# A change to a kernel

A Trainium2 kernel in raw Bass. Each change is traced through the code before it is run; then its result is given, and at the end why.

## The inputs

From the reference program:

~~~python
kernel_name = 'mk_xattn_seq_d1_seqx_r2_f32fa6'
~~~

The reference program's inputs, by name, type and shape:

~~~text
x: float32 [2, 2048, 640]
ctx_768: float32 [2, 128, 384]
L0_xattn_Wq: float32 [640, 640]
L0_xattn_Wk: float32 [384, 640]
L0_xattn_Wv: float32 [384, 640]
L0_xattn_Wq_ca: float32 [4, 640]
L0_xattn_Wk_ca: float32 [384, 640]
L0_xattn_Wv_ca: float32 [384, 640]
L0_xattn_Wout: float32 [640, 640]
L0_xattn_b_out: float32 [640]
~~~

## The kernel

This version passes the check below. Parts that the changes do not touch are left out, as marked.

~~~python
import numpy as np
import concourse.bass as bass
from concourse import mybir
from contextlib import ExitStack
F32, F32R = mybir.dt.float32, mybir.dt.float32r
ALU, ACT, AX = mybir.AluOpType, mybir.ActivationFunctionType, mybir.AxisListType
P = 128
B, S, H = 2, 2048, 640
NH, D = 8, 80
CAD = 384
NT = 4
NK = P - NT
SCALE = float(D) ** -0.5
TILES = S // P
KT = H // P
CT = CAD // P
SETS, R = 2, 4
SW = R * NK
BANK = 512
SLOTS = 32
HALF = H // 2
CHUNKS = TILES // 2
ES = 2 * R
AHEAD = 6
UNITS = CT * NH // 2
HALVES = (range(UNITS // 2), range(UNITS // 2, UNITS))
VW_ORDER = [14, 15] + list(range(14))
RAW_AT = 2 * -(-KT * SETS * R * P // (2 * NH * NK))
RELOADS = 16 * (1 + KT)
MXB = CHUNKS * UNITS
def gather_pairs():
    index = np.linspace(0, CAD - 1, S).astype(np.int64)
    assert (index == (np.arange(S) * (CAD - 1)) // (S - 1)).all()
    return [(i, c) for i in range(TILES)
            for c in range(index[i * P] // P, index[i * P + P - 1] // P + 1)]
def build(nc, x, ctx_in, wq, wk, wv, wqca, wkca, wvca, wout, bout, out):
    pairs = gather_pairs()
    ctx = ExitStack()
    with ctx:
        def sb(name, shape, dt=F32):
            return ctx.enter_context(nc.sbuf_tensor(name, shape, dt))
        def sem(name):
            return ctx.enter_context(nc.semaphore(name))
# ... lines 44 to 60 left out
        as_ = sb("as_", [P, CT, NH, SLOTS])
        aT = sb("aT", [P, SETS, CAD], F32R)
        gk = sb("gk", [P, 4, P], F32R)
        mpart = sb("mpart", [P, CHUNKS, CT * NH])
        mraw = sb("mraw", [P, CT, NH])
# ... lines 66 to 74 left out
        with nc.sbuf_tensor("ex", [P, TILES, NH, NK], F32) as ex:
            pass
        with (nc.sbuf_tensor("wq_in", [P, KT, H], F32) as wq_in, nc.sbuf_tensor("wkv_in", [P, 4, CT, H], F32) as wkv_in,
              nc.sbuf_tensor("ctx_tok", [P, B, CAD], F32) as ctx_tok, nc.sbuf_tensor("ctxT", [P, CT, B, P], F32) as ctxT,
              nc.sbuf_tensor("ones_row", [1, P], F32) as ones_row, nc.sbuf_tensor("wqca_in", [NT, H], F32) as wqca_in):
            pass
        with nc.sbuf_tensor("raws", [P, B, KT * SETS, R, P], F32) as raws:
            raw, raw_next = raws[:, 0], raws[:, 1]
        reserve_ex = sb("reserve_ex", [P, TILES * NH * NK])
        with nc.sbuf_tensor("hs1", [P, CT, NH, D], F32) as hs1:
            pass
        xT_hi = sb("xT_hi", [P, 2, KT, P], F32R)
        xT_lo = sb("xT_lo", [P, 2, KT, P], F32R)
        with nc.sbuf_tensor("kT", [P, NH, B, P], F32) as kT, nc.sbuf_tensor("vT_next", [D, NH, P], F32) as vT_next:
            pass
        with nc.sbuf_tensor("gT", [P, SETS, S], F32R) as gT:
            with nc.sbuf_tensor("aTm", [P, R, CAD], F32R) as aTm:
                pass
            with nc.sbuf_tensor("e", [P, ES, CAD], F32) as e:
                pass
        with nc.sbuf_tensor("ns0", [D + 1, R, CAD], F32) as ns0, nc.sbuf_tensor("ns1", [D + 1, R, CAD], F32) as ns1:
            pass
        with nc.sbuf_tensor("hs1T", [P, CT, KT, P], F32) as hs1T:
            pass
        probs = sb("probs", [P, 2, NH, P])
        pT_hi = sb("pT_hi", [P, 2, NH, P], F32R)
        pT_lo = sb("pT_lo", [P, 2, NH, P], F32R)
        res = sb("res", [P, 2, H])
        PS = ctx.enter_context(nc.psum_tensor("PS", [P, 8, BANK], F32))
        def flat(first, banks=2):
            return PS[:, first:first + banks, :].rearrange("p b n -> p (b n)")
        def scores_of(u):
            return PS[:, 4 + 2 * u:6 + 2 * u, :]
        def g_of(u):
            return scores_of(u)[:, :, SW:SW + R * NT].rearrange("p s (r t) -> p s r t", r=R)
        assert ES * CAD + 4 * R * (D + 1) <= 14 * HALF
        def e_half(half):
            return half[:, 0:ES * CAD].rearrange("p (r n) -> p r n", r=ES)
        def xb_half(half):
            return half[:, ES * CAD:ES * CAD + 4 * R * (D + 1)].rearrange("p (k n) -> p k n", k=4)
        def mm(half):
            return half[:, :].rearrange("p (k s n) -> p k s n", k=KT, s=SETS)
        def vw(half):
            return half[:, :].rearrange("p (h f n) -> p h f n", h=NH, f=2)
        def raw_ps_of(n, half):
            return PS[:, 2 * (n % 4) + half, :].rearrange("p (r b k) -> p b r k", r=R // 2, b=B)
        def raw_to(n, half):
            return raws[:, :, n, half * R // 2:(half + 1) * R // 2, :]
        def nsum_of(h):
            return (ns0, ns1)[h // R][:, h % R, :]
        def p2x_bank(i):
            return 2 if i < 2 else 5
        def vw_bank(n):
            return (4 if VW_ORDER.index(n) < 2 else 6) + n % 2
        raw_kept = nc.dram_tensor("raw_kept", (P, KT * SETS, R, P), F32, kind="Internal").ap()
        vT_kept = nc.dram_tensor("vT_kept", (D, NH, P), F32, kind="Internal").ap()
        sel_made, mask_made, gs_set = sem("sel_made"), sem("mask_made"), sem("gs_set")
        ident0, ident_made = sem("ident0"), sem("ident_made")
        wca_ps, wca_made = sem("wca_ps"), sem("wca_made")
        ctx_in_s, wkv_in_s, wq_in_s, wout_in_s = sem("ctx_loaded"), [sem("wk_loaded"), sem("wv_loaded")], [sem("wq_loaded0"), sem("wq_loaded1")], sem("wout_loaded")
# ... lines 135 to 142 left out
        sc_ps, top_made, negmax_made, exp_made = sem("sc_ps"), sem("top_made"), sem("negmax_made"), sem("exp_made")
        gs_hi, gs_made, gT_ps, gT_made = sem("gs_hi"), sem("gs_made"), sem("gT_ps"), sem("gT_made")
        rinv_made = sem("rinv_made")
        vw_ps, vwh_made, vwl_made = sem("vw_ps"), sem("vwh_made"), sem("vwl_made")
        aT_ps, aT_made = sem("aT_ps"), sem("aT_made")
        mx_ps, mx_made, asm_hi, asm_made = sem("mx_ps"), sem("mx_made"), sem("asm_hi"), sem("asm_made")
# ... lines 149 to 154 left out
        mpart_made = sem("mpart_made")
        nsa_made, nsd_made = sem("nsa_made"), sem("nsd_made")
        gk_made, sT_ps, e_made, pv_done, eh3_made = sem("gk_made"), sem("sT_ps"), sem("e_made"), sem("pv_done"), sem("eh3_made")
# ... lines 158 to 180 left out
            def load_x(b, i, u):
                sp.dma_start(xin[:, u, :], x_rows[bass.ds(i * P + b * S, P), :]).then_inc(x_in[u], 16)
# ... lines 183 to 197 left out
                    def load_xb(kt, k):
                        sp.dma_start(xb[:, k, :, 0:D], x_rows[bass.ds(kt * P + b * S, P), s * R * D:(s + 1) * R * D]
                                     .rearrange("p (r d) -> p r d", r=R)).then_inc(xb_in[k], 16)
# ... lines 201 to 215 left out
                def store(i, u):
                    sp.wait_ge(res_made, i + (b * TILES + 2))
                    sp.dma_start(out_rows[bass.ds(i * P + b * S, P), :], res[:, u, :]).then_inc(stored[u], 16)
                def store_and_load(steps):
                    with steps as ni:
                        i = ni * 2
                        for u in range(2):
                            store(i + u, u)
                            load_x(b, i + (u + 2), u)
# ... lines 225 to 239 left out
        def _(pool):
# ... lines 241 to 256 left out
            for n, (i, c) in enumerate(pairs):
                base = (CAD - 1) * P * i - (S - 1) * P * c
                nc.gpsimd.affine_select(out=sel[:, n, :], in_=sel[:, n, :], compare_op=ALU.is_ge, fill=0.0, base=base,
                                        pattern=[[CAD - 1, P]], channel_multiplier=-(S - 1)).then_inc(sel_made, 1)
            pool.wait_ge(sel_made, 1 + len(pairs))
            for n, (i, c) in enumerate(pairs):
# ... lines 263 to 266 left out
            with pool.Fori(0, B) as b:
                def key_stack(s, kt, k):
                    nc.gpsimd.tensor_tensor(gk[:, k, :], gT[:, s, bass.ds(kt * P, P)].bitcast(F32),
                                            one[:, 0:1].broadcast_to([P, P]), ALU.mult).then_inc(gk_made, 1)
                def x_low(kt, k):
                    pool.wait_ge(xh_made, b * 2 * TILES + kt + 1)
                    nc.gpsimd.tensor_tensor(xb_half(mm_lo)[:, k, :], xb[:, k].rearrange("p r d -> p (r d)"),
                                            xb_half(mm_hi)[:, k, :].bitcast(F32), ALU.subtract).then_inc(xl_made, 1)
                def low3(kt, k):
                    at3 = k % 2 * R + R - 1
                    pool.wait_ge(eh3_made, b * 2 * TILES + kt + 1)
                    nc.gpsimd.tensor_tensor(e_half(mm_lo)[:, at3, :], e[:, at3, :], e_half(mm_hi)[:, at3, :].bitcast(F32),
                                            ALU.subtract).then_inc(elo3_made, 1)
                pool.wait_ge(wca_made, 1)
                pool.wait_ge(res_made, 1 + b * TILES)
                for s in range(SETS):
                    nc.gpsimd.tensor_tensor(mm(mm_hi)[:, :, s, SW:BANK].rearrange("p k (r t) -> p k r t", r=R), wca[:, :, s * R:(s + 1) * R, :],
                                            one[:, 0:1].unsqueeze(2).unsqueeze(3).broadcast_to([P, KT, R, NT]), ALU.mult).then_inc(mmg_hi, 1)
                pool.wait_ge(mmg_hi, b * SETS + SETS)
                for s in range(SETS):
# ... lines 287 to 294 left out
                for s in range(SETS):
                    at = s * TILES
                    def step(kt, k, first=False, last=False):
                        if not (first and s == 0 and k == 0):
                            pool.wait_ge(sT_ps, b * 128 + at * 4 + kt * 4 + 4 * k)
                        if last and k >= 1:
                            if s + 1 < SETS:
                                key_stack(s + 1, k - 1, k - 1)
                        else:
                            key_stack(s, kt + (k + 3), (k + 3) % 4)
                        if not (last and k == 3 and s + 1 == SETS):
                            x_low(kt + (at + k + 1), (k + 1) % 4)
                        low3(kt + (at + k), k)
# ... lines 308 to 316 left out
                pool.wait_ge(s2_ps, b + 1)
                def normalise(i, u, p2x_part=None):
                    nc.gpsimd.tensor_tensor(probs[:, u, :, 0:NK], ex[:, bass.ds(i, 1)].rearrange("p a h k -> p (a h) k"),
                                            rinv[:, bass.ds(i, 1), :].rearrange("p a h -> p (a h)").unsqueeze(2)
                                            .broadcast_to([P, NH, NK]), ALU.mult)
                    if p2x_part is not None:
                        pool.wait_ge(p2x_made, 2 * b + p2x_part)
                    nc.gpsimd.tensor_tensor(probs[:, u, :, NK:P], p2x[:, bass.ds(i, 1)].rearrange("p a h k -> p (a h) k"),
                                            one[:, 0:1].unsqueeze(2).broadcast_to([P, NH, NT]), ALU.mult).then_inc(probs_made, 1)
                normalise(0, 0, 1)
                normalise(1, 1, 2)
# ... lines 328 to 333 left out
        def _(act):
            act.wait_ge(rows_zero, 1)
            for h in range(NH):
                act.wait_ge(wqT_ps, h + 1)
                nc.scalar.activation(wh[0:D, h, :], flat(2 * (h % 2))[0:D, 0:H], ACT.Copy).then_inc(wqT_made, 1)
            for n in range(KT * SETS):
                act.wait_ge(raw_ps, n + 1)
                nc.scalar.activation(raw_to(n, 0), raw_ps_of(n, 0), ACT.Copy).then_inc(raw_made_a, 1)
            with act.Fori(0, B) as b:
                def xT(i, u, ring=True):
                    act.wait_ge(xT_ps, b * TILES + i + 1)
                    if ring:
                        act.wait_ge(sc_ps, b * TILES + i + (-1))
                    nc.scalar.activation(xT_hi[:, u].rearrange("p k n -> p (k n)"), flat(0)[:, 0:H],
                                         ACT.Copy).then_inc(xTh_made, 1)
                xT(0, 0, False)
                act.wait_ge(raw_made_a, KT * SETS)
                act.wait_ge(raw_made_d, KT * SETS)
                act.wait_ge(reload_in, 16 + b * RELOADS)
                act.wait_ge(res_made, 1 + b * TILES)
                def mm_high(n):
                    nc.scalar.activation(mm(mm_hi)[:, n // 2, n % 2, 0:SW].rearrange("p (r k) -> p r k", r=R),
                                         raw[:, n, :, 0:NK], ACT.Copy).then_inc(mmh_made, 1)
                def soft(i, u):
                    act.wait_ge(negmax_made, b * TILES + i + 1)
                    for h in range(NH):
                        last = nc.scalar.activation(
                            ex[:, bass.ds(i, 1), h, :].rearrange("p a k -> p (a k)"),
                            scores_of(u)[:, h // R, (h % R) * NK:(h % R + 1) * NK], ACT.Exp,
                            bias=negmax[:, u, h:h + 1], scale=SCALE, accum_out=sums[:, u, h:h + 1])
                    last.then_inc(exp_made, 1)
                def g(i):
                    act.wait_ge(gT_ps, b * TILES + i + 1)
                    nc.scalar.activation(gT[:, :, bass.ds(i * P, P)], PS[:, 1, P:P + SETS * P].rearrange("p (s n) -> p s n", s=SETS),
                                         ACT.Copy).then_inc(gT_made, 1)
                mm_high(0)
                mm_high(1)
                for n in range(2, KT * SETS):
                    mm_high(n)
                xT(1, 1, False)
                act.wait_ge(aTm_ps, b + 1)
                act.wait_ge(aTm_zero, b + 1)
                for r in range(R):
                    nc.scalar.activation(aTm[r * SLOTS:r * SLOTS + 16, r, :], PS[r * SLOTS:r * SLOTS + 16, 2, 0:CAD],
                                         ACT.Copy).then_inc(aTm_made, 1)
                act.wait_ge(kept, KT * 16)
                xT(2, 0)
                soft(0, 0)
# ... lines 382 to 392 left out
                g(TILES - 2)
                def vw_high(*ns):
                    for n in ns:
                        act.wait_ge(vw_ps, b * 2 * NH + VW_ORDER.index(n) + 1)
                        nc.scalar.activation(vw(mm_hi)[:, n // 2, n % 2, :], PS[:, vw_bank(n), 0:HALF], ACT.Copy).then_inc(vwh_made, 1)
                vw_high(14, 15)
                g(TILES - 1)
                soft(TILES - 1, 1)
                def x_high(kt, k):
                    act.wait_ge(xb_in[k], b * 128 + (kt - k) * 4 + 16)
                    nc.scalar.activation(xb_half(mm_hi)[:, k, :], xb[:, k].rearrange("p r d -> p (r d)"), ACT.Copy)\
                        .then_inc(xh_made, 1)
                x_high(0, 0)
                act.wait_ge(aT_ps, b * SETS + 1)
                nc.scalar.activation(aT[:, 0, :], PS[:, 0, 0:CAD], ACT.Copy).then_inc(aT_made, 1)
                def take_sums(s, r):
                    act.wait_ge(pv_done, b * 128 + s * 64 + (61 + r))
                    nc.scalar.activation(nsum_of(s * R + r), PS[0:D + 1, r, 0:CAD], ACT.Copy).then_inc(nsa_made, 1)
                def key_exps(kt, k, next_x=True, sums_of=None):
                    for r in range(R):
                        act.wait_ge(sT_ps, b * 128 + kt * 4 + (r + 1))
                        nc.scalar.activation(e[:, k % 2 * R + r, :], PS[:, 4 + r, 0:CAD], ACT.Exp, scale=SCALE).then_inc(e_made, 1)
                        if r == 1 and next_x:
                            x_high(kt + 1, (k + 1) % 4)
                        if sums_of is not None and r == (2, 0)[k]:
                            take_sums(sums_of, (0, 2)[k])
                    nc.scalar.activation(e_half(mm_hi)[:, k % 2 * R + R - 1, :], PS[:, 3 + R, 0:CAD], ACT.Exp, scale=SCALE)\
                        .then_inc(eh3_made, 1)
                for u in range(2):
                    act.wait_ge(stored[u], b * TILES // 2 * 16 + 16)
                for s in range(SETS):
                    at = s * TILES
                    for k in range(4):
                        key_exps(at + k, k, sums_of=(0 if s and k < 2 else None))
                    with act.Fori(1, TILES // 4 - 1) as nkt:
                        kt = nkt * 4
                        for k in range(4):
                            key_exps(kt + (at + k), k)
                    for k in range(4):
                        key_exps(at + TILES - 4 + k, k, next_x=(k < 3 or s + 1 < SETS))
                for r in (0, 2):
                    take_sums(1, r)
                def hT(c):
                    act.wait_ge(hT_ps, b * CT + c + 1)
                    nc.scalar.activation(hs1T[:, c].rearrange("p k n -> p (k n)"), flat((4, 2, 4)[c])[:, 0:H],
                                         ACT.Copy).then_inc(hT_made, 1)
                vw_high(0, 1, 2, 3)
                hT(0)
# ... lines 441 to 444 left out
                vw_high(8, 9)
                act.wait_ge(s2_made, b + 1)
                nc.scalar.activation(e2[:, :, :], s2[:, :, :], ACT.Exp, scale=SCALE).then_inc(e2_made, 1)
                vw_high(10, 11)
                def pT(i, u, ring=True):
                    act.wait_ge(pT_ps, b * TILES + i + 1)
                    if ring:
                        act.wait_ge(out_ps, b * TILES + i + (-1))
                    nc.scalar.activation(pT_hi[:, u].rearrange("p h n -> p (h n)"), flat(2 * u), ACT.Copy).then_inc(pTh_made, 1)
                pT(0, 0, False)
                vw_high(12, 13)
# ... lines 456 to 461 left out
        def _(dve):
# ... lines 463 to 470 left out
            for rows in (kT, vT):
                nc.vector.memset(rows[64:P], 0.0).then_inc(rows_zero, 1)
            nc.vector.memset(as_[:, :, :, :], 0.0).then_inc(gs_set, 1)
            nc.vector.memset(xb[:, :, :, :], 1.0).then_inc(gs_set, 1)
            nc.vector.memset(res[:, :, :], 0.0).then_inc(res_made, 1)
            nc.vector.memset(mpart[:, :, :], 0.0).then_inc(mx_made, 1)
            nc.vector.memset(mraw[:, :, :], 0.0).then_inc(mx_made, 1)
            dve.wait_ge(gs_set, 1)
            nc.vector.memset(gs[:, :, :, 16:18], 1.0).then_inc(gs_set, 1)
            dve.wait_ge(ctxT_ps, 1)
            nc.vector.tensor_copy(ctxT[:, :, :, :].rearrange("p c b n -> p (c b n)"), flat(4)[:, 0:B * CAD]).then_inc(ctxT_made, 1)
            dve.wait_ge(ctxT_made, 1)
            nc.vector.tensor_copy(caT[:, :, :, :], ctxT[:, :, :, NK:P].rearrange("p c b t -> p b c t")).then_inc(caT_made, 1)
# ... lines 484 to 491 left out
            with dve.Fori(0, B) as b:
                def xT(i, u):
                    dve.wait_ge(xTh_made, b * TILES + i + 1)
                    nc.vector.tensor_tensor(xT_lo[:, u].rearrange("p k n -> p (k n)"), flat(0)[:, 0:H],
                                            xT_hi[:, u].bitcast(F32).rearrange("p k n -> p (k n)"), ALU.subtract).then_inc(xTl_made, 1)
                xT(0, 0)
                def mm_low(n):
                    dve.wait_ge(mmh_made, b * KT * SETS + n + 1)
                    nc.vector.tensor_tensor(mm(mm_lo)[:, n // 2, n % 2, 0:SW].rearrange("p (r k) -> p r k", r=R), raw[:, n, :, 0:NK],
                                            mm(mm_hi)[:, n // 2, n % 2, 0:SW].bitcast(F32).rearrange("p (r k) -> p r k", r=R),
                                            ALU.subtract).then_inc(mml_made, 1)
                def gs_half(u, s, lo):
                    return gs[:, u, s * R:(s + 1) * R, 8 * lo:8 * lo + 8].rearrange("p r (a t) -> p r a t", a=2)
                def g_rep(u, s):
                    return g_of(u)[:, s].unsqueeze(2).broadcast_to([P, R, 2, NT])
                def soft(i, u, first=False, between=None):
                    dve.wait_ge(sc_ps, b * TILES + i + 1)
                    def maxima():
                        if not first:
                            dve.wait_ge(exp_made, b * TILES + i + (-1))
                        nc.vector.tensor_reduce(top[:, u, :].rearrange("p (s r) -> p s r", s=SETS), scores_of(u)[:, :, 0:SW].rearrange("p s (r k) -> p s r k", r=R),
                                                AX.X, ALU.max).then_inc(top_made, 1)
                    if between is None:
                        maxima()
                    if not first:
                        dve.wait_ge(gT_ps, b * TILES + i + (-1))
                    for s in range(SETS):
                        nc.vector.tensor_copy(gs_half(u, s, 0).bitcast(F32R), g_rep(u, s)).then_inc(gs_hi, 1)
                    dve.wait_ge(gs_hi, b * 2 * TILES + i * 2 + 2)
                    for s in range(SETS):
                        last = nc.vector.tensor_tensor(gs_half(u, s, 1).bitcast(F32R), g_rep(u, s), gs_half(u, s, 0), ALU.subtract)
                    last.then_inc(gs_made, 1)
                    if between is not None:
                        between()
                        maxima()
                    dve.wait_ge(top_made, b * TILES + i + 1)
                    dve.wait_ge(gs_made, b * TILES + i + 1)
                    nc.vector.tensor_scalar(negmax[:, u, :], top[:, u, :], -SCALE, None, ALU.mult).then_inc(negmax_made, 1)
                def inv(i, u):
                    dve.wait_ge(exp_made, b * TILES + i + 1)
                    nc.vector.reciprocal(rinv[:, bass.ds(i, 1), :].rearrange("p a h -> p (a h)"), sums[:, u, :]).then_inc(rinv_made, 1)
                def units(chunk, ps, banks=2):
                    for p in ps:
                        dve.wait_ge(mx_ps, b * MXB + chunk * UNITS + p + 1)
                        nc.vector.tensor_reduce(mpart[:, bass.ds(chunk, 1), 2 * p:2 * p + 2].rearrange("p a n -> p (a n)"),
                                                PS[:, 2 + p % banks, :].rearrange("p (h n) -> p h n", h=2), AX.X, ALU.max)\
                            .then_inc(mx_made, 1)
                dve.wait_ge(mx_made, 2)
                mm_low(0)
                mm_low(1)
                for n in range(2, KT * SETS):
                    mm_low(n)
                xT(1, 1)
                nc.vector.tensor_copy(wk2[:, :, :, :].rearrange("p k h t -> p (k h) t"),
                                      raw[:, :, :, NK:P].rearrange("p n r t -> p (n r) t")).then_inc(wk2_made, 1)
                nc.vector.memset(aTm[:, :, :].bitcast(F32), 0.0).then_inc(aTm_zero, 1)
                dve.wait_ge(caT_made, 1)
                dve.wait_ge(gs_set, 4)
                def as_half(c, lo):
                    return as_[:, c, :, 0:16].rearrange("p h (a l t) -> p h a l t", a=2, l=2)[:, :, :, lo, :]
                def ca(c):
                    return caT[:, bass.ds(b, 1), c, :].rearrange("p a t -> p (a t)").unsqueeze(1).unsqueeze(1)\
                        .broadcast_to([P, NH, 2, NT])
# ... lines 555 to 557 left out
                for c in range(CT):
                    nc.vector.tensor_tensor(as_half(c, 1).bitcast(F32R), ca(c), as_half(c, 0), ALU.subtract).then_inc(as_made, 1)
                xT(2, 0)
                soft(0, 0, True)
# ... lines 562 to 572 left out
                soft(TILES - 2, 0)
                units(CHUNKS - 2, range(UNITS))
                inv(TILES - 2, 0)
                def vw_low(*ns):
                    for n in ns:
                        dve.wait_ge(vwh_made, b * 2 * NH + VW_ORDER.index(n) + 1)
                        nc.vector.tensor_tensor(vw(mm_lo)[:, n // 2, n % 2, :], PS[:, vw_bank(n), 0:HALF],
                                                vw(mm_hi)[:, n // 2, n % 2, :].bitcast(F32), ALU.subtract).then_inc(vwl_made, 1)
                soft(TILES - 1, 1, between=lambda: vw_low(14, 15))
                units(CHUNKS - 1, range(UNITS), 4)
                inv(TILES - 1, 1)
                dve.wait_ge(mx_made, (b + 1) * MXB + 2)
                nc.vector.tensor_reduce(mraw[:, :, :].rearrange("p c h -> p (c h)"), mpart[:, :, :].rearrange("p k n -> p n k"),
                                        AX.X, ALU.max).then_inc(mpart_made, 1)
                dve.wait_ge(mpart_made, b + 1)
                nc.vector.tensor_scalar(as_[:, :, :, 16].bitcast(F32R), mraw[:, :, :], -1.0, None, ALU.mult).then_inc(asm_hi, 1)
                dve.wait_ge(asm_hi, b + 1)
                nc.vector.scalar_tensor_tensor(as_[:, :, :, 17].bitcast(F32R), mraw[:, :, :], -1.0, as_[:, :, :, 16],
                                               ALU.mult, ALU.subtract).then_inc(asm_made, 1)
                dve.wait_ge(aT_ps, b * SETS + SETS)
                nc.vector.tensor_copy(aT[:, 1, :], PS[:, 1, 0:CAD]).then_inc(aT_made, 1)
                def take_sums(s, r):
                    dve.wait_ge(pv_done, b * 128 + s * 64 + (61 + r))
                    nc.vector.tensor_copy(nsum_of(s * R + r), PS[0:D + 1, r, 0:CAD]).then_inc(nsd_made, 1)
                for s in range(SETS):
                    def high(kt, u, r):
                        dve.wait_ge(e_made, b * 128 + s * 64 + kt * 4 + (r + 1))
                        nc.vector.tensor_copy(e_half(mm_hi)[:, u * R + r, :], e[:, u * R + r, :]).then_inc(ehi_made, 1)
                    def low(kt, u, r):
                        dve.wait_ge(ehi_made, b * 96 + s * 48 + kt * 3 + (r + 1))
                        nc.vector.tensor_tensor(e_half(mm_lo)[:, u * R + r, :], e[:, u * R + r, :],
                                                e_half(mm_hi)[:, u * R + r, :].bitcast(F32), ALU.subtract).then_inc(elo_made, 1)
                    def exp_halves(kt, u, sums_of=None):
                        high(kt, u, 0)
                        if sums_of is not None and u == 1:
                            take_sums(sums_of, 3)
                        high(kt, u, 1)
                        low(kt, u, 0)
                        high(kt, u, 2)
                        if sums_of is not None and u == 0:
                            take_sums(sums_of, 1)
                        low(kt, u, 1)
                        low(kt, u, 2)
                    for u in range(2):
                        exp_halves(u, u, 0 if s else None)
                    with dve.Fori(1, TILES // 2) as nkt:
                        kt = nkt * 2
                        for u in range(2):
                            exp_halves(kt + u, u)
                for r in (1, 3):
                    take_sums(1, r)
                def value_rows(c):
                    at = (0, 2, 0)[c]
                    ps = PS[:, at:at + 2, 0:R * (D + 1)].rearrange("p s (r d) -> p s r d", r=R)
                    dve.wait_ge(nT_ps, b * CT + c + 1)
                    nc.vector.reciprocal(rl[:, c, :].rearrange("p (s r) -> p s r", s=SETS), ps[:, :, :, D]).then_inc(rl_made, 1)
                    dve.wait_ge(rl_made, b * CT + c + 1)
                    for s in range(SETS):
                        last = nc.vector.tensor_tensor(hs1[:, c, s * R:(s + 1) * R, :], ps[:, s, :, 0:D],
                                                       rl[:, c, s * R:(s + 1) * R].unsqueeze(2).broadcast_to([P, R, D]), ALU.mult)
                    last.then_inc(hs1_made, 1)
                vw_low(0, 1)
# ... lines 635 to 640 left out
                sc2 = PS[:, 0, 0:CT * NH * NT].rearrange("p (g t) -> p g t", t=NT)
                nc.vector.tensor_reduce(m2[:, :], sc2, AX.X, ALU.max).then_inc(m2_made, 1)
                dve.wait_ge(m2_made, b + 1)
                nc.vector.tensor_tensor(s2[:, :, :], sc2, m2[:, :].unsqueeze(2).broadcast_to([P, CT * NH, NT]), ALU.subtract).then_inc(s2_made, 1)
                dve.wait_ge(e2_made, b + 1)
                nc.vector.tensor_reduce(l2[:, :], e2[:, :, :], AX.X, ALU.add).then_inc(l2_made, 1)
                dve.wait_ge(l2_made, b + 1)
                nc.vector.reciprocal(r2[:, :], l2[:, :]).then_inc(r2_made, 1)
                dve.wait_ge(r2_made, b + 1)
                nc.vector.tensor_tensor(p2[:, :, :].rearrange("p c (h t) -> p (c h) t", t=NT), e2[:, :, :],
                                        r2[:, :].unsqueeze(2).broadcast_to([P, CT * NH, NT]), ALU.mult).then_inc(p2_made, 1)
                vw_low(10, 11)
                def pT(i, u):
                    dve.wait_ge(pTh_made, b * TILES + i + 1)
                    nc.vector.tensor_tensor(pT_lo[:, u].rearrange("p h n -> p (h n)"), flat(2 * u),
                                            pT_hi[:, u].bitcast(F32).rearrange("p h n -> p (h n)"), ALU.subtract).then_inc(pTl_made, 1)
                def take_p2x(n, i0, i1):
                    dve.wait_ge(p2x_ps, 2 * b + n + 1)
                    nc.vector.tensor_copy(p2x[:, i0:i1].rearrange("p i h t -> p (i h t)"), PS[:, p2x_bank(i0), i0 * 32:i1 * 32])\
                        .then_inc(p2x_made, 1)
                take_p2x(0, 0, 2)
                def add_x(i, u):
                    dve.wait_ge(out_ps, b * TILES + i + 1)
                    dve.wait_ge(x_in[u], b * TILES * 16 + (TILES // 2 + 1) * 16 + (i - u) * 8)
                    dve.wait_ge(stored[u], 16 + b * (TILES // 2) * 16 + (i - u) * 8)
                    nc.vector.tensor_tensor(res[:, u, :].rearrange("p (f n) -> p f n", f=2), PS[:, 4 + 2 * u:6 + 2 * u, 0:HALF],
                                            xin[:, u, :].rearrange("p (f n) -> p f n", f=2), ALU.add).then_inc(res_made, 1)
# ... lines 668 to 679 left out
        def _(pe):
# ... lines 681 to 727 left out
            pe.wait_ge(raw_made_d, KT * SETS - 1)
            with pe.Fori(0, B) as b:
                def xT(i, u, first=False):
                    pe.wait_ge(x_in[u], b * TILES * 16 + (i - u) * 8 + 16)
                    if not first:
                        pe.wait_ge(gT_made, b * TILES + i + (-2))
                    for j in range(KT):
                        last = nc.tensor.transpose(flat(0)[:, j * P:(j + 1) * P], xin[:, u, j * P:(j + 1) * P], ident[:, :])
                    last.then_inc(xT_ps, 1)
                def pair_scores(chunk, p, banks=2):
                    pe.wait_ge(mx_made, b * MXB + chunk * UNITS + max(min(p, 1) + 1, p + 3 - banks))
                    c, h = 2 * p // NH, 2 * p % NH
                    for k in range(2):
                        last = mul(PS[:, 2 + p % banks, k * 2 * P:(k + 1) * 2 * P], aTm[:, (h + k) % R, c * P:(c + 1) * P],
                                   gT[:, h // R, bass.ds(chunk * 2 * P, 2 * P)], start=True, stop=True)
                    last.then_inc(mx_ps, 1)
                def step(i, u, next_x=True, first=False, g=True, g_first=False, chunk=None, pairs=(), spaced=3, begin=False):
                    if next_x:
                        xT(i + 1, 1 - u)
                    pe.wait_ge(xTh_made if begin else xTl_made, b * TILES + i + 1)
                    if not first:
                        pe.wait_ge(exp_made, b * TILES + i + (-1))
                    done = 0
                    todo = list(pairs)
                    at = 31 - spaced * len(todo)
                    for j in range(KT):
                        if begin and j == 3:
                            xT(1, 1, True)
                        for n, (l, rr) in enumerate(((xT_hi, mm_hi), (xT_lo, mm_hi), (xT_hi, mm_lo))):
                            if begin:
                                if n == 0:
                                    pe.wait_ge(mmh_made, b * KT * SETS + (j + 1) * SETS)
                                elif n == 1:
                                    pe.wait_ge(xTl_made, b * TILES + i + 1)
                                else:
                                    pe.wait_ge(mml_made, b * KT * SETS + (j + 1) * SETS)
                                    pe.wait_ge(mmg_made, (b + 1) * SETS)
                            for s in range(SETS):
                                last = mul(scores_of(u)[:, s, :], l[:, u, j, :], mm(rr)[:, j, s, :],
                                           start=(j == 0 and n == 0), stop=(j == KT - 1 and n == 2))
                                done += 1
                                if g and done == 20:
                                    if next_x:
                                        pe.wait_ge(xTl_made, b * TILES + i + 2)
                                    g_stack(i + (-1), 1 - u, first=g_first)
                                if todo and done >= at and (done - at) % spaced == 0:
                                    pair_scores(chunk, todo.pop(0))
                    last.then_inc(sc_ps, 1)
                    assert not todo
                def g_stack(i, u, first=False):
                    if not first:
                        pe.wait_ge(gT_made, b * TILES + i)
                    pe.wait_ge(gs_made, b * TILES + i + 1)
                    for s in range(SETS):
                        last = nc.tensor.transpose(PS[:, 1, P + s * P:P + (s + 1) * P],
                                                   gs[:, u, s * R:(s + 1) * R, :].rearrange("p r n -> p (r n)"), ident[:, :])
                    last.then_inc(gT_ps, 1)
# ... lines 785 to 803 left out
                step(TILES - 1, 1, next_x=False, chunk=CHUNKS - 2, pairs=range(UNITS), spaced=2)
                def vw_product(*ns):
                    for n in ns:
                        h, f = n // 2, n % 2
                        if VW_ORDER.index(n) >= 2:
                            pe.wait_ge(vwl_made, b * 2 * NH + VW_ORDER.index(n) - 1)
                        mul(PS[:, vw_bank(n), 0:HALF], vT[:, h, :], wh[:, h, f * HALF:(f + 1) * HALF],
                            start=True, stop=True).then_inc(vw_ps, 1)
                pe.wait_ge(wout_in_s, 32)
                pe.wait_ge(reload_in, 16 + b * RELOADS)
                pe.wait_ge(exp_made, (b + 1) * TILES - 1)
                vw_product(14, 15)
                g_stack(TILES - 1, 1)
                pe.wait_ge(gT_made, (b + 1) * TILES)
                for p in range(UNITS):
                    if p == 2:
                        pe.wait_ge(vwl_made, b * 2 * NH + 2)
                    pair_scores(CHUNKS - 1, p, 4)
                pe.wait_ge(asm_made, b + 1)
                for s in range(SETS):
                    for c in range(CT):
                        last = nc.tensor.transpose(PS[:, s, c * P:(c + 1) * P],
                                                   as_[:, c, s * R:(s + 1) * R, :].rearrange("p r n -> p (r n)"), ident[:, :])
                    last.then_inc(aT_ps, 1)
                pe.wait_ge(aT_made, (b + 1) * SETS)
                pe.wait_ge(exp_made, (b + 1) * TILES)
                def sT(s, kt, k, r, first=False):
                    if not first:
                        if r < R - 1:
                            pe.wait_ge(e_made, b * 128 + s * 64 + kt * 4 + (r - 3))
                        else:
                            pe.wait_ge(eh3_made, b * 2 * TILES + s * TILES + kt)
                    if r == 0:
                        pe.wait_ge(gk_made, b * 2 * TILES + s * TILES + kt + 1)
                    mul(PS[:, 4 + r, 0:CAD], gk[r * SLOTS:r * SLOTS + 18, k, :], aT[r * SLOTS:r * SLOTS + 18, s, :],
                        start=True, stop=True).then_inc(sT_ps, 1)
                def pv(s, kt, k, r, start=False, stop=False):
                    if r == 0:
                        pe.wait_ge(xl_made, b * 2 * TILES + s * TILES + kt + 1)
                    if r < R - 1:
                        pe.wait_ge(elo_made, b * 96 + s * 48 + kt * 3 + (r + 1))
                    else:
                        pe.wait_ge(elo3_made, b * 2 * TILES + s * TILES + kt + 1)
                    for n, (xx, ee) in enumerate(((mm_hi, mm_hi), (mm_lo, mm_hi), (mm_hi, mm_lo))):
                        last = mul(PS[0:D + 1, r, 0:CAD], xb_half(xx)[:, k, r * (D + 1):(r + 1) * (D + 1)],
                                   e_half(ee)[:, k % 2 * R + r, :], start=(start and n == 0), stop=(stop and n == 2))
                    last.then_inc(pv_done, 1)
                def key_tile(s, kt, k, start=False, left=TILES):
                    for r in range(R):
                        if start and s:
                            if r % 2:
                                pe.wait_ge(nsd_made, b * R + (r + 1) // 2)
                            else:
                                pe.wait_ge(nsa_made, b * R + r // 2 + 1)
                        pv(s, kt, k, r, start, left == 1)
                        dk, rr = (r + AHEAD) // R, (r + AHEAD) % R
                        if dk < left:
                            sT(s, kt + dk, (k + dk) % 4, rr)
                        elif s + 1 < SETS:
                            sT(s + 1, dk - left, (k + dk) % 4, rr)
                for n in range(AHEAD):
                    sT(0, n // R, n // R, n % R, n < R)
                for s in range(SETS):
                    for kt in range(4):
                        key_tile(s, kt, kt, start=(kt == 0))
                    with pe.Fori(1, TILES // 4 - 1) as nkt:
                        kt = nkt * 4
                        for k in range(4):
                            key_tile(s, kt + k, k)
                    for k in range(4):
                        key_tile(s, TILES - 4 + k, k, left=4 - k)
                def sums_T(c):
                    for h in range(NH):
                        at = (h % R) * (D + 1)
                        last = nc.tensor.transpose(PS[:, (0, 2, 0)[c] + h // R, at:at + D + 1], nsum_of(h)[:, c * P:(c + 1) * P],
                                                   ident[0:D + 1, 0:D + 1])
                    last.then_inc(nT_ps, 1)
                def values_T(c):
                    pe.wait_ge(hs1_made, b * CT + c + 1)
                    for j in range(KT):
                        last = nc.tensor.transpose(flat((4, 2, 4)[c])[:, j * P:(j + 1) * P],
                                                   hs1[:, c].rearrange("p h d -> p (h d)")[:, j * P:(j + 1) * P], ident[:, :])
                    last.then_inc(hT_ps, 1)
# ... lines 887 to 908 left out
                vw_product(10, 11)
                def pT(i, u, first=False):
                    pe.wait_ge(probs_made, b * TILES + i + 1)
                    if not first:
                        pe.wait_ge(pTl_made, b * TILES + i + (-1))
                    for h in range(NH):
                        last = nc.tensor.transpose(flat(2 * u)[:, h * P:(h + 1) * P], probs[:, u, h, :], ident[:, :])
                    last.then_inc(pT_ps, 1)
                pe.wait_ge(sel_made, 1 + 2 * len(pairs))
                pe.wait_ge(p2_made, b + 1)
                for n, (i, c) in enumerate(pairs):
# ... lines 920 to 923 left out
                    if (i, pairs[min(n + 1, len(pairs) - 1)][0]) == (4, 5):
                        pT(0, 0, True)
                def output(i, u, first=False):
                    pe.wait_ge(pTl_made, b * TILES + i + 1)
                    if not first:
                        pe.wait_ge(res_made, 1 + b * TILES + i + (-1))
                    for h in range(NH):
                        if first and i == 0:
                            pe.wait_ge(vwl_made, b * 2 * NH + max(VW_ORDER.index(2 * k + 1) + 1 for k in range(h + 1)))
                        for n, (l, rr) in enumerate(((pT_hi, mm_hi), (pT_hi, mm_lo), (pT_lo, mm_hi))):
                            for f in range(2):
                                last = mul(PS[:, 4 + 2 * u + f, 0:HALF], l[:, u, h, :], vw(rr)[:, h, f, :],
                                           start=(h == 0 and n == 0), stop=(h == NH - 1 and n == 2))
                    last.then_inc(out_ps, 1)
# ... lines 938 to 951 left out
_INS = ['x', 'ctx_768', 'L0_xattn_Wq', 'L0_xattn_Wk', 'L0_xattn_Wv', 'L0_xattn_Wq_ca', 'L0_xattn_Wk_ca', 'L0_xattn_Wv_ca',
        'L0_xattn_Wout', 'L0_xattn_b_out']
def kernel(**inputs):
# ... lines 955 to 958 left out
    for name in _INS:
        a = np.ascontiguousarray(inputs[name])
        arrays[f"in_{name}"] = a
        args.append(nc.dram_tensor(f"in_{name}", a.shape, mybir.dt.from_np(a.dtype), kind="ExternalInput").ap())
    args.append(nc.dram_tensor("out_0", (B, S, H), F32, kind="ExternalOutput").ap())
# ... lines 964 to 967 left out
~~~

## The check

Each version is built for the chip and then run in the instruction-level simulator with its race detector on. The run must end, and the outputs must be finite and agree with the reference within bounds. A version can fail by a data race, a semaphore race, a deadlock, NaN or inf, wrong values, a read of memory that it has not written, or a refusal by the build. The simulator fills memory that was never written with NaN and refuses most reads of bytes that still belong to an earlier tile. The race detector takes semaphore waits and drains, with what follows from them, as order. Queue order serves between TensorE's matmuls and transposes, except in the row-tile case below; on another engine it does not order a compute instruction's write after an earlier compute instruction's read, whatever the distance. It also counts as data races, when nothing orders them, two engines on one PSUM bank and 32-partition quadrant, reads included; two matmuls from different row tiles of one tiling mode into one bank and quadrant; and two Pool instructions in which different Q7 cores both read or both write the same 16 partitions, the cores being counted from each operand's start partition. A wait on an engine's compute instruction covers its earlier compute instructions. Most reads of SBUF or PSUM bytes last written under another tensor's name are refused, padding included.

## Change 1, to the kernel above

~~~diff
--- before.py
+++ after.py
@@ -27,6 +27,7 @@
 VW_ORDER = [14, 15] + list(range(14))
 RAW_AT = 2 * -(-KT * SETS * R * P // (2 * NH * NK))
 RELOADS = 16 * (1 + KT)
+LAST = [p for s in range(SETS) for p in range(UNITS) if 2 * p % NH // R == s]
 MXB = CHUNKS * UNITS
 def gather_pairs():
     index = np.linspace(0, CAD - 1, S).astype(np.int64)
@@ -122,6 +123,10 @@
             return raws[:, :, n, half * R // 2:(half + 1) * R // 2, :]
         def nsum_of(h):
             return (ns0, ns1)[h // R][:, h % R, :]
+        def last_bank(n):
+            return 2 + n % 4 if n < UNITS // 2 else 2 + n % 2
+        def aT_bank(s):
+            return (0, 3)[s]
         def p2x_bank(i):
             return 2 if i < 2 else 5
         def vw_bank(n):
@@ -403,17 +408,21 @@
                     nc.scalar.activation(xb_half(mm_hi)[:, k, :], xb[:, k].rearrange("p r d -> p (r d)"), ACT.Copy)\
                         .then_inc(xh_made, 1)
                 x_high(0, 0)
-                act.wait_ge(aT_ps, b * SETS + 1)
-                nc.scalar.activation(aT[:, 0, :], PS[:, 0, 0:CAD], ACT.Copy).then_inc(aT_made, 1)
+                def stack(s):
+                    act.wait_ge(aT_ps, b * SETS + s + 1)
+                    nc.scalar.activation(aT[:, s, :], PS[:, aT_bank(s), 0:CAD], ACT.Copy).then_inc(aT_made, 1)
+                stack(0)
                 def take_sums(s, r):
                     act.wait_ge(pv_done, b * 128 + s * 64 + (61 + r))
                     nc.scalar.activation(nsum_of(s * R + r), PS[0:D + 1, r, 0:CAD], ACT.Copy).then_inc(nsa_made, 1)
-                def key_exps(kt, k, next_x=True, sums_of=None):
+                def key_exps(kt, k, next_x=True, sums_of=None, stack_too=False):
                     for r in range(R):
                         act.wait_ge(sT_ps, b * 128 + kt * 4 + (r + 1))
                         nc.scalar.activation(e[:, k % 2 * R + r, :], PS[:, 4 + r, 0:CAD], ACT.Exp, scale=SCALE).then_inc(e_made, 1)
                         if r == 1 and next_x:
                             x_high(kt + 1, (k + 1) % 4)
+                            if stack_too:
+                                stack(1)
                         if sums_of is not None and r == (2, 0)[k]:
                             take_sums(sums_of, (0, 2)[k])
                     nc.scalar.activation(e_half(mm_hi)[:, k % 2 * R + R - 1, :], PS[:, 3 + R, 0:CAD], ACT.Exp, scale=SCALE)\
@@ -423,7 +432,7 @@
                 for s in range(SETS):
                     at = s * TILES
                     for k in range(4):
-                        key_exps(at + k, k, sums_of=(0 if s and k < 2 else None))
+                        key_exps(at + k, k, sums_of=(0 if s and k < 2 else None), stack_too=(s == 0 and k == 1))
                     with act.Fori(1, TILES // 4 - 1) as nkt:
                         kt = nkt * 4
                         for k in range(4):
@@ -530,11 +539,12 @@
                 def inv(i, u):
                     dve.wait_ge(exp_made, b * TILES + i + 1)
                     nc.vector.reciprocal(rinv[:, bass.ds(i, 1), :].rearrange("p a h -> p (a h)"), sums[:, u, :]).then_inc(rinv_made, 1)
-                def units(chunk, ps, banks=2):
-                    for p in ps:
-                        dve.wait_ge(mx_ps, b * MXB + chunk * UNITS + p + 1)
+                def units(chunk, ps, order=range(UNITS), bank=lambda n: 2 + n % 2):
+                    for n in ps:
+                        p = order[n]
+                        dve.wait_ge(mx_ps, b * MXB + chunk * UNITS + n + 1)
                         nc.vector.tensor_reduce(mpart[:, bass.ds(chunk, 1), 2 * p:2 * p + 2].rearrange("p a n -> p (a n)"),
-                                                PS[:, 2 + p % banks, :].rearrange("p (h n) -> p h n", h=2), AX.X, ALU.max)\
+                                                PS[:, bank(n), :].rearrange("p (h n) -> p h n", h=2), AX.X, ALU.max)\
                             .then_inc(mx_made, 1)
                 dve.wait_ge(mx_made, 2)
                 mm_low(0)
@@ -579,18 +589,17 @@
                         nc.vector.tensor_tensor(vw(mm_lo)[:, n // 2, n % 2, :], PS[:, vw_bank(n), 0:HALF],
                                                 vw(mm_hi)[:, n // 2, n % 2, :].bitcast(F32), ALU.subtract).then_inc(vwl_made, 1)
                 soft(TILES - 1, 1, between=lambda: vw_low(14, 15))
-                units(CHUNKS - 1, range(UNITS), 4)
-                inv(TILES - 1, 1)
-                dve.wait_ge(mx_made, (b + 1) * MXB + 2)
-                nc.vector.tensor_reduce(mraw[:, :, :].rearrange("p c h -> p (c h)"), mpart[:, :, :].rearrange("p k n -> p n k"),
-                                        AX.X, ALU.max).then_inc(mpart_made, 1)
-                dve.wait_ge(mpart_made, b + 1)
-                nc.vector.tensor_scalar(as_[:, :, :, 16].bitcast(F32R), mraw[:, :, :], -1.0, None, ALU.mult).then_inc(asm_hi, 1)
-                dve.wait_ge(asm_hi, b + 1)
-                nc.vector.scalar_tensor_tensor(as_[:, :, :, 17].bitcast(F32R), mraw[:, :, :], -1.0, as_[:, :, :, 16],
-                                               ALU.mult, ALU.subtract).then_inc(asm_made, 1)
-                dve.wait_ge(aT_ps, b * SETS + SETS)
-                nc.vector.tensor_copy(aT[:, 1, :], PS[:, 1, 0:CAD]).then_inc(aT_made, 1)
+                for s in range(SETS):
+                    units(CHUNKS - 1, range(s * UNITS // 2, (s + 1) * UNITS // 2), LAST, last_bank)
+                    dve.wait_ge(mx_made, b * MXB + (CHUNKS - 1) * UNITS + (s + 1) * UNITS // 2 + 2)
+                    hs = slice(s * R, (s + 1) * R)
+                    nc.vector.tensor_reduce(mraw[:, :, hs], mpart[:, :, :].rearrange("p k (c h) -> p c h k", c=CT)[:, :, hs, :],
+                                            AX.X, ALU.max).then_inc(mpart_made, 1)
+                    dve.wait_ge(mpart_made, b * SETS + s + 1)
+                    nc.vector.tensor_scalar(as_[:, :, hs, 16].bitcast(F32R), mraw[:, :, hs], -1.0, None, ALU.mult).then_inc(asm_hi, 1)
+                    dve.wait_ge(asm_hi, b * SETS + s + 1)
+                    nc.vector.scalar_tensor_tensor(as_[:, :, hs, 17].bitcast(F32R), mraw[:, :, hs], -1.0, as_[:, :, hs, 16],
+                                                   ALU.mult, ALU.subtract).then_inc(asm_made, 1)
                 def take_sums(s, r):
                     dve.wait_ge(pv_done, b * 128 + s * 64 + (61 + r))
                     nc.vector.tensor_copy(nsum_of(s * R + r), PS[0:D + 1, r, 0:CAD]).then_inc(nsd_made, 1)
@@ -621,6 +630,7 @@
                             exp_halves(kt + u, u)
                 for r in (1, 3):
                     take_sums(1, r)
+                inv(TILES - 1, 1)
                 def value_rows(c):
                     at = (0, 2, 0)[c]
                     ps = PS[:, at:at + 2, 0:R * (D + 1)].rearrange("p s (r d) -> p s r d", r=R)
@@ -734,13 +744,17 @@
                     for j in range(KT):
                         last = nc.tensor.transpose(flat(0)[:, j * P:(j + 1) * P], xin[:, u, j * P:(j + 1) * P], ident[:, :])
                     last.then_inc(xT_ps, 1)
-                def pair_scores(chunk, p, banks=2):
-                    pe.wait_ge(mx_made, b * MXB + chunk * UNITS + max(min(p, 1) + 1, p + 3 - banks))
+                def pair_scores(chunk, n, last=False):
+                    if not last:
+                        p, bank, count = n, 2 + n % 2, n + 1
+                    else:
+                        p, bank, count = LAST[n], last_bank(n), n + 1 if n < 2 or n >= UNITS // 2 else max(n - 1, 2)
+                    pe.wait_ge(mx_made, b * MXB + chunk * UNITS + count)
                     c, h = 2 * p // NH, 2 * p % NH
                     for k in range(2):
-                        last = mul(PS[:, 2 + p % banks, k * 2 * P:(k + 1) * 2 * P], aTm[:, (h + k) % R, c * P:(c + 1) * P],
+                        done = mul(PS[:, bank, k * 2 * P:(k + 1) * 2 * P], aTm[:, (h + k) % R, c * P:(c + 1) * P],
                                    gT[:, h // R, bass.ds(chunk * 2 * P, 2 * P)], start=True, stop=True)
-                    last.then_inc(mx_ps, 1)
+                    done.then_inc(mx_ps, 1)
                 def step(i, u, next_x=True, first=False, g=True, g_first=False, chunk=None, pairs=(), spaced=3, begin=False):
                     if next_x:
                         xT(i + 1, 1 - u)
@@ -815,18 +829,20 @@
                 vw_product(14, 15)
                 g_stack(TILES - 1, 1)
                 pe.wait_ge(gT_made, (b + 1) * TILES)
-                for p in range(UNITS):
-                    if p == 2:
-                        pe.wait_ge(vwl_made, b * 2 * NH + 2)
-                    pair_scores(CHUNKS - 1, p, 4)
-                pe.wait_ge(asm_made, b + 1)
-                for s in range(SETS):
+                def last_pairs(ns):
+                    for n in ns:
+                        if n == 2:
+                            pe.wait_ge(vwl_made, b * 2 * NH + 2)
+                        pair_scores(CHUNKS - 1, n, True)
+                def stack(s):
+                    pe.wait_ge(asm_made, b * SETS + s + 1)
                     for c in range(CT):
-                        last = nc.tensor.transpose(PS[:, s, c * P:(c + 1) * P],
+                        last = nc.tensor.transpose(PS[:, aT_bank(s), c * P:(c + 1) * P],
                                                    as_[:, c, s * R:(s + 1) * R, :].rearrange("p r n -> p (r n)"), ident[:, :])
                     last.then_inc(aT_ps, 1)
-                pe.wait_ge(aT_made, (b + 1) * SETS)
-                pe.wait_ge(exp_made, (b + 1) * TILES)
+                last_pairs(range(UNITS // 2 + 2))
+                stack(0)
+                last_pairs(range(UNITS // 2 + 2, UNITS - 2))
                 def sT(s, kt, k, r, first=False):
                     if not first:
                         if r < R - 1:
@@ -855,13 +871,21 @@
                                 pe.wait_ge(nsd_made, b * R + (r + 1) // 2)
                             else:
                                 pe.wait_ge(nsa_made, b * R + r // 2 + 1)
+                        if start and s == 0 and r == 1:
+                            stack(1)
+                        if start and s == 0 and r == R - 1:
+                            pe.wait_ge(aT_made, b * SETS + SETS)
                         pv(s, kt, k, r, start, left == 1)
                         dk, rr = (r + AHEAD) // R, (r + AHEAD) % R
                         if dk < left:
                             sT(s, kt + dk, (k + dk) % 4, rr)
                         elif s + 1 < SETS:
                             sT(s + 1, dk - left, (k + dk) % 4, rr)
+                pe.wait_ge(aT_made, b * SETS + 1)
+                pe.wait_ge(exp_made, (b + 1) * TILES)
                 for n in range(AHEAD):
+                    if n == R:
+                        last_pairs(range(UNITS - 2, UNITS))
                     sT(0, n // R, n // R, n % R, n < R)
                 for s in range(SETS):
                     for kt in range(4):
~~~

### Trace

1. The diff, in order.
- `LAST`: an order of the 12 units by set.
- `last_bank`, `aT_bank`: PSUM banks 2-5 for the last chunk; banks 0 and 3 for the stacks instead of 0 and 1.
- ACT: `stack(s)` copies both stacks; `stack(1)` sits in `key_exps(1, 1)`, after `x_high`.
- DVE `units`: takes an order and a bank function; `mpart`, `mx_ps`, `mx_made`.
- DVE tail: `mraw`, `as_` columns 16 and 17, per set; `mpart_made`, `asm_hi`, `asm_made` counted per set; the `aT[:, 1]` copy and its `aT_ps` wait go; `inv(TILES - 1, 1)` moves after the sums.
- PE `pair_scores`: new counts and banks.
- PE: `last_pairs` and `stack` split; the waits on `aT_made` and `exp_made` move; units 10 and 11 move between `sT` numbers 3 and 4; `stack(1)` goes into `key_tile`.

2. Order and banks. UNITS is 12. `2 * p % NH // R == 0` holds for p%4 in {0, 1}, so LAST = 0,1,4,5,8,9,2,3,6,7,10,11. Set 0 covers heads 0-3 for all three c, set 1 heads 4-7. Banks for n=0..5 are 2,3,4,5,2,3; for n=6..11 they are 2,3,2,3,2,3.

3. Do the `mx_made` counts free each bank? The two memsets give 2, so value 2+m means m units reduced.
- n=0 waits +1 and n=1 waits +2 above the chunk base: units 10 and 11 of the previous chunk, in banks 2 and 3, are reduced.
- n=2 and n=3 wait +2; banks 4 and 5 were used by `vw_product(14, 15)`, and `pe.wait_ge(vwl_made, b * 2 * NH + 2)` covers both reads.
- n=4 waits +3 (unit 0, bank 2); n=5 waits +4 (unit 1).
- n=6 waits +7 (unit 4); n=11 waits +12 (unit 9, bank 3).
The counts hold. For ordinary chunks `n + 1` equals the old expression at banks=2: 1, 2, 3, up to 12.

4. DVE tail. After units 0-5 the wait is base+8 (6 units); after 6-11 it is base+14. `mraw[:, :, hs]` has shape [128,3,4], and the reduce input has shape [128,3,4,8]. `mpart_made`, `asm_hi` and `asm_made` advance by 2 a batch, matching `b * SETS + s + 1`. The read after write on DVE has waits between, as the Trainium skill's Vector page requires. Set 1 writes `as_` heads 4-7 while PE's `stack(0)` reads heads 0-3, so those are disjoint. In the next batch, a write of `mraw` follows the old reads through asm_made → PE transposes → aT → sT → e_made, which DVE waits on.

5. Stacks in PSUM. `stack(0)` goes to bank 0, last used by the x transposes; PE already waited on `xTl_made` for tile 15. `stack(1)` goes to bank 3 after `asm_made` 2, hence after unit 11 was reduced. `pv` r=0 writes bank 0 after `aT_made` +1; r=2 writes bank 2 after PE's `asm_made` +2; r=3 writes bank 3 after the added `aT_made` +2 wait. Banks 4-7 for the first `sT`: units 2 and 3 are covered by `asm_made` +1, banks 6 and 7 by the exp_made wait. No bank conflict remains here.

6. Can it deadlock? PE: units 0-7, stack(0), units 8-9, four `sT`, units 10-11 (need 8 and 9 reduced, which DVE can do), two more `sT`, then pv r=0. ACT reaches `stack(1)` after sT_ps 6, which the prologue supplies. PE's `stack(1)` needs pv r=0, which needs `elo_made` 1; DVE gets there once units 10 and 11 are in. `sT(0, 1, 1, 2)` needs e_made 3, from `key_exps(0, 0)`. The wait for `aT_made` +2 precedes pv r=3, and ACT's copy needs only sT_ps 6 and aT_ps 2. No cycle appears on the printed lines.

7. `inv(TILES - 1, 1)` reads `sums[:, 1]` and writes `rinv` late. The printed writers of `sums` are the exps of the tile steps, next in the following batch. The Pool waits around its use of `rinv` are left out. Nothing printed contradicts the move.

8. What do units 10 and 11 read now that they come after four `sT`? `aTm[:, (h + k) % R, c * P:(c + 1) * P]`. LAST[10]=10: c=20//8=2, h=4, so slots 0 and 1, columns 256-383. LAST[11]=11: c=2, h=6, so slots 2 and 3. Is `aTm` still intact? The allocations are
`with nc.sbuf_tensor("aTm", [P, R, CAD], F32R) as aTm: pass`
`with nc.sbuf_tensor("e", [P, ES, CAD], F32) as e: pass`
both inside the `gT` block. The first is released before the second is taken, so they start at one address. `aTm` has 4·384·4 = 6144 bytes a partition; `e` has 8·384·4 = 12288. Slot r of `aTm` is slot r of `e`. The memset of `aTm` repeated inside the batch loop fits that reuse.

9. When is `e` written? ACT in `key_exps(0, 0)`: `act.wait_ge(sT_ps, b * 128 + kt * 4 + (r + 1))`, then `nc.scalar.activation(e[:, k % 2 * R + r, :], ...)`. For r=0 it needs only sT_ps +1, which PE's first `sT` posts. PE then issues `sT` 1-3 and only after them `last_pairs(range(UNITS - 2, UNITS))`, reading slots 0-3.

10. Is there an order between that exp and unit 10's read? PE's wait before unit 10 is `mx_made` base+11, a DVE count; DVE's units wait on `mx_ps`, never on an exp of this phase. ACT's waits before the exp are `stored`, `xb_in`, `aT_ps` +1 and sT_ps +1; none is posted by units 10 or 11. The next e_made wait on PE comes at `sT` number 4, after the units. So ACT's write to slot 0 and PE's read of slots 0 and 1 are unordered; the same goes for slots 2 and 3 with unit 11, since `sT` 2 and 3 also precede it. Formerly all 12 units were reduced, through `asm_made`, before any `sT`. Issue order on PE cannot help: the write is on another engine. The suspicion stands.

11. Weighing. Counts, banks, per-set columns and progress close. The fault is `e` written over `aTm` before units 10 and 11 have read it, unordered on every schedule and already in the first batch. Should the exp land first, the same read would meet bytes under the name `e`, a refusal second to the race; wrong maxima would come after that. The forecast is a data race between ACT's exps and PE's last pair matmuls.

Verdict before the run: it fails with a data race (chance of passing: 4 in 100).

### Result

The version failed with a data race.

~~~text
RaceCondition: Single-core race (core 0)
WRITE(e) without proper synchronization with prior op READ(aTm) which is PE instruction #980, but this WRITE is only synchronized with PE instructions through #976.
Prior Instruction I-4064 :  PE Matmult wait:S[mx_made]>=R[PE_tmp_4061] out=[dt.float32@PS_set+1024:[[4096, 128], [1, 256]]] in=[dt.float32r@gT_set+3840:[[4096, 128], [1, 256]], dt.float32r@aTm_set+256:[[1536, 128], [1, 128]]] start_tensor_calc=True stop_tensor_calc=True tile_size=(128, 128) tile_position=(0, 0) 
Current Instruction I-1526 : ACT Activation wait:S[sT_ps]>=R[Activation_tmp_1523] out=[dt.float32@e_set:[[3072, 128], [1, 384]]] in=[dt.float32@PS_set+2048:[[4096, 128], [1, 384]], 0, 0.11180339887498948, 0] func=ActivationFunctionType.Exp  update:S[e_made]++1
~~~

## Trying a fix

Step 10 found it. PE #980, reading `aTm_set+256` into `PS_set+1024`, is unit 10's first matmul; the current write is ACT's exp into `e_set`, ordered through #976 only. ACT must wait for units 10 and 11; a `mx_ps` wait there keeps PE's new order.

~~~diff
--- before.py
+++ after.py
@@ -430,4 +430,5 @@
                 for u in range(2):
                     act.wait_ge(stored[u], b * TILES // 2 * 16 + 16)
+                act.wait_ge(mx_ps, (b + 1) * MXB)
                 for s in range(SETS):
                     at = s * TILES
~~~

`mx_ps` reaches `(b + 1) * MXB` only with unit 11, so every exp into `e` follows all `aTm` reads. PE alone posts it, in order. Deadlock is the new risk: units 10 and 11 need only DVE's reductions of 8 and 9, and the four earlier `sT` need no exp of this phase. `stack(0)` and `x_high(0, 0)` stand before the wait. The left-out Pool and DVE lines around the moved `inv` remain the main doubt. Chance of passing: 88 in 100.

The patched version passed the check.

The added wait is the only line that differs, and with it the race is gone; the patched version was not run on a chip. The wait cures the fault. It orders slightly more than the bytes need: the exps into slots 0 and 1 need only unit 10, yet they wait for unit 11 too. PE keeps its new order. Moving units 10 and 11 ahead of the first `sT` should also serve, at the cost of that order (not run).

## Why change 1 failed

By the check's stated rule, a wait on an engine's compute instruction covers its earlier compute instructions, not those it issues later. Where two tensors share bytes, another engine's write under the new name therefore has to be ordered after the last read of those bytes under the old one, by a wait on that read's own increment or on something ordered after it. Before the change, PE issued all twelve units ahead of every `sT`, so the `sT_ps` wait covered their reads of `aTm`.

The Trainium skill's architecture page calls unsynchronised concurrent access to the same memory a real hazard, so a chip could also read overwritten operands (not run).

The trace in hindsight. The forecast of a data race was right. Steps 8 to 10 decided it, and they hold: the shared address, the wait for the first `sT` alone, and the units placed after four `sT`. Step 6 says that ACT's copy for `stack(1)` needs only two counts; in ACT's order it also follows `x_high(2, 2)`, which waits on `xb_in[2]`, and this did not change the outcome. Step 7 rested partly on left-out Pool lines. The patched version keeps the bank order, the per-set counts, the split stacks and the moved `inv`, and it passed, which settles those doubts for the check. The message does not name the unordered pairs on slots 1 to 3; the wait on `mx_ps` for both units orders those as well.

To carry over. When the last reads of a buffer are moved past the instruction whose increment releases another engine, find what next writes those bytes, under any name, and check that each such write is ordered after the last read of its bytes: if another engine writes, by a wait on that read's own increment or on something ordered after it.
